# A change to a kernel

A Trainium2 kernel in Tile. Each change is traced through the code before it is run; then its result is given, and at the end why.

## The inputs

The reference program's inputs, by name, type and shape:

~~~text
L0_attn_x: float32 [16, 512, 128]
L0_attn_Wq: float32 [128, 128]
L0_attn_Wk: float32 [128, 32]
L0_attn_Wv: float32 [128, 32]
L0_attn_Wo: float32 [128, 128]
L0_ffn_Win: float32 [128, 64]
L0_ffn_bin_: float32 [64]
L0_ffn_W1: float32 [64, 16]
L0_ffn_b1: float32 [64, 16]
L0_ffn_W2: float32 [64, 16]
L0_ffn_b2: float32 [64]
L0_ffn_Wout: float32 [64, 128]
L0_ffn_bout: float32 [128]
L1_attn_W_toP: float32 [128, 64]
L1_attn_W_U: float32 [128, 64, 4]
L1_attn_W_F: float32 [128, 64]
L1_attn_W_V: float32 [64, 4]
L1_attn_W_lam: float32 [64, 64]
L1_attn_B_mat: float32 [64, 64]
L1_attn_C_mat: float32 [64, 64]
L1_attn_W_fromP: float32 [64, 128]
L1_ffn_gate_w: float32 [8, 128]
L1_ffn_w1: float32 [8, 128, 512]
L1_ffn_w2: float32 [8, 512, 128]
~~~

## The kernel

This version passes the check below. Parts that the changes do not touch are left out, as marked.

~~~python
from contextlib import ExitStack
import concourse.bass as bass
import concourse.tile as tile
from concourse import mybir
from concourse.masks import make_causal_mask, make_identity
from concourse._compat import with_exitstack
F32 = mybir.dt.float32
U32 = mybir.dt.uint32
BF16 = mybir.dt.bfloat16
F16 = mybir.dt.float16
AF = mybir.ActivationFunctionType
ALU = mybir.AluOpType
AX = mybir.AxisListType
P = 128
S = 512
NT = S // P
D = 128
M = 64
MH = M // 2
NI = 4
NV = 4
HD = 8
NR = 4
NG = 4
NH = NR * NG
NQP = 10
NKP = 3
MXR = 96
E = 8
F = 512
NF = F // P
CAP = 128
GB = 8
IN, OUT = 38, 8
LATE = 28
AHEAD = 5
EPS = 1e-5
NEG = -1.0e30
LOWEST = -3.0e38
# ... lines 40 to 49 left out
):
    nc = tc.nc
    B = x_in.shape[0]
    PSUM = bass.MemoryType.PSUM
    const = ctx.enter_context(tc.tile_pool(name="const", bufs=1))
    x = []
    for b in range(B):
        xt = const.tile([P, NT, D], F32, name=f"x{b}")
        x.append(xt)
    def load(b):
        nc.sync.dma_start(out=x[b], in_=x_in[b].rearrange("(c p) d -> p c d", p=P))
    load(0)
    xnd = [tc.dram_tile([S, D], F32, name=f"xnd{b}") for b in range(B)]
    ident = const.tile([P, P], F32, name="ident")
    make_identity(nc, ident)
    mhalf = const.tile([P, NT], F32, name="mhalf")
    nc.gpsimd.memset(mhalf, -0.5)
    gate_sb = const.tile([E, D], F32, name="gate_sb")
    gateT = const.tile([D, E], F32, name="gateT")
    NG2 = B // GB
    scores = [const.tile([P, NT, GB, E], F32, name=f"scores{g}") for g in range(NG2)]
    tokT = [const.tile([CAP, GB * E], F32, name=f"tokT{g}") for g in range(NG2)]
    tokI = [const.tile([CAP, GB * E], U32, name=f"tokI{g}") for g in range(NG2)]
    gainT = [const.tile([CAP, GB * E], F32, name=f"gainT{g}") for g in range(NG2)]
    with ExitStack() as ph:
        cst = ph.enter_context(tc.tile_pool(name="p1_const", bufs=1))
        small = ph.enter_context(tc.tile_pool(name="p1_small", bufs=4))
        w2p = ph.enter_context(tc.tile_pool(name="p1_w2", bufs=2))
        w1p = ph.enter_context(tc.tile_pool(name="p1_w1", bufs=1))
        vap = ph.enter_context(tc.tile_pool(name="p1_va", bufs=4))
        hp = ph.enter_context(tc.tile_pool(name="p1_h", bufs=5))
        ptp = ph.enter_context(tc.tile_pool(name="p1_pt", bufs=2))
        mm = ph.enter_context(tc.tile_pool(name="p1_mm", bufs=2, space=PSUM))
        avp = ph.enter_context(tc.tile_pool(name="p1_av", bufs=1, space=PSUM))
        kap = ph.enter_context(tc.tile_pool(name="p1_ka", bufs=1, space=PSUM))
        scp = ph.enter_context(tc.tile_pool(name="p1_sc", bufs=2, space=PSUM))
        stp = ph.enter_context(tc.tile_pool(name="p1_st", bufs=2, space=PSUM))
        qkp = ph.enter_context(tc.tile_pool(name="qk", bufs=1))
        rtp = ph.enter_context(tc.tile_pool(name="rt", bufs=1))
        center = cst.tile([D, D], F32, name="center")
        nc.vector.tensor_scalar_add(center, ident, -1.0 / D)
        win = cst.tile([D, 2, NI, MH], F32, name="win")
        binc = cst.tile([P, 2], F32, name="binc")
        kw1 = cst.tile([P, 2, NV], F32, name="kw1")
        kb1 = cst.tile([P, 2, NV], F32, name="kb1")
        kw2 = cst.tile([P, 2, NV], F32, name="kw2")
        def inner(dst, src):
            for half in range(2):
                rows = src[half * MH : (half + 1) * MH, :]
                nc.scalar.dma_start(out=dst[:, half, :], in_=rows.rearrange("m (i v) -> i m v", i=NI))
        for half in range(2):
# ... lines 101 to 103 left out
        for half in range(2):
# ... lines 105 to 108 left out
        kb2 = cst.tile([P, 1], F32, name="kb2")
        nc.gpsimd.memset(kb2, 0.0)
        wout = cst.tile([P, D], F32, name="wout")
        for half in range(2):
# ... lines 113 to 116 left out
        bout = cst.tile([1, D], F32, name="bout")
        nc.scalar.dma_start(out=bout, in_=bout_in.unsqueeze(0))
        nc.scalar.dma_start(out=gate_sb, in_=gate_in)
        rbias = cst.tile([P, 2, NV], F32, name="rbias")
        w2d = cst.tile([P, 2, NV, MH], F32, name="w2d")
        eye4 = cst.tile([P, MH], F32, name="eye4")
        ones = cst.tile([1, P], F32, name="ones1")
        onec = cst.tile([P, 1], F32, name="onec")
        kcr = cst.tile([1, D], F32, name="kcr")
        kcst = cst.tile([P, D], F32, name="kcst")
        KR = NR * HD
        wq = cst.tile([D, NH, HD], F32, name="wq")
        nc.sync.dma_start(out=wq, in_=wq_in.rearrange("k (h d) -> k h d", d=HD))
        wk = cst.tile([D, 2, NR, HD], F32, name="wk")
        nc.sync.dma_start(out=wk[:, 0, :, :], in_=wk_in.rearrange("k (h d) -> k h d", d=HD))
        wv = cst.tile([D, KR], F32, name="wv")
        nc.sync.dma_start(out=wv, in_=wv_in)
        wo = cst.tile([D, D], F32, name="wo")
        nc.sync.dma_start(out=wo, in_=wo_in)
        rope = cst.tile([P, 2, S], F32, name="rope")
# ... lines 137 to 140 left out
        wqr = cst.tile([D, NH, HD], F32, name="wqr")
        identb = cst.tile([P, P], BF16, name="identb")
        causal = cst.tile([P, S], BF16, name="causal")
        below = cst.tile([P, S], BF16, name="below")
        own = causal[:, S - P : S]
        QP = [qkp.tile([P, NG, S], BF16, name=f"qp{i}", tag=f"qp{i}") for i in range(NQP)]
        KP = [qkp.tile([P, NR, S], BF16, name=f"kp{i}", tag=f"kp{i}") for i in range(NKP)]
        ROWS = slice(0, MXR + 3)
        def packed(b):
            return [QP[(NR * b + r) % NQP] for r in range(NR)], KP[b % NKP]
        wlam = cst.tile([P, P], F32, name="wlam")
# ... lines 152 to 155 left out
        wf = cst.tile([D, M], F32, name="wf")
        nc.sync.dma_start(out=wf, in_=wf_in)
        lbias = cst.tile([P, 1], F32, name="lbias")
        wb = cst.tile([D, M], F32, name="wb")
        wx = cst.tile([D, D], F32, name="wx")
        wc = cst.tile([P, D], F32, name="wc")
        ph.enter_context(tc.manual_schedule(engines={
            mybir.EngineType.PE, mybir.EngineType.Activation, mybir.EngineType.DVE, mybir.EngineType.Pool}))
        def step(g):
            return g is not None and next(g, g) is not g
        def run(g):
            while step(g):
                pass
        MOST = {"pe": 1.5, "dve": 1.15, "act": 0.85, "pool": 1.45}
        room, paced, now = dict(MOST), [False], [0]
        def need(**work):
            while paced[0] and any(w > room[e] for e, w in work.items()):
                yield
            for e, w in work.items():
                room[e] -= w
        def take(**work):
            for e, w in work.items():
                room[e] -= w
        def refill():
            now[0] += 1
            room.update(MOST)
        held, kan_held = [0], [0]
        def bank(shape, dtype, name, work=0.0):
            while held[0] == 2 or (paced[0] and work > room["pe"]):
                yield
            room["pe"] -= work
            held[0] += 1
            return mm.tile(shape, dtype, name=name, tag="mm")
        def freed():
            held[0] -= 1
        def together(*gs):
            got, live = [None] * len(gs), list(enumerate(gs))
            while live:
                left = []
                for i, g in live:
# ... lines 196 to 204 left out
        def norm(xt, name="kan_xT", pool=None, whole=False):
            st = small.tile([P, NT, 6], F32, name="ln_st")
            mv = small.tile([P, NT, 2], F32, name="ln_mv")
            for c in range(NT):
                if c % 2 == 0:
                    yield from need(dve=0.55)
                nc.vector.bn_stats(out=st[:, c, :], in_=xt[:, c, :])
            yield
            yield from need(dve=0.6, pool=1.4)
            for c in range(NT):
                nc.vector.bn_aggr(out=mv[:, c, :], in_=st[:, c, :])
            rstd = small.tile([P, NT], F32, name="ln_rstd")
            nc.gpsimd.tensor_scalar_add(rstd, mv[:, :, 1], EPS)
            nc.gpsimd.tensor_tensor(rstd, rstd, mhalf, ALU.pow)
            yield
            yield
            yield
            xl = w2p.tile([P, NT, D], F32, name="kan_x")
            if whole:
                for c in range(NT):
                    if c % 2 == 0:
                        yield from need(dve=0.85)
                    nc.vector.tensor_scalar(xl[:, c, :], xt[:, c, :], mv[:, c, 0:1], rstd[:, c : c + 1],
                                            ALU.subtract, ALU.mult)
            else:
                yield from need(dve=0.8)
                nc.vector.tensor_mul(xl, xt, rstd.unsqueeze(2).to_broadcast([P, NT, D]))
            yield
            yield
            xT = yield from turned(xl, name, pool or w2p)
            return xl, xT
        def turned(src, name, pool):
            ps = yield from bank([P, NT, P], F32, "ps_t", 0.55)
            for c in range(NT):
                nc.tensor.transpose(ps[:, c, :], src[:, c, :], ident)
            yield
            dst = pool.tile([P, S], F32, name=name)
            take(act=0.6)
            nc.scalar.copy(dst, ps.rearrange("p c q -> p (c q)"))
            freed()
            yield
            yield
            return dst
        def kan(b):
            _, xT = yield from norm(x[b])
            while kan_held[0]:
                yield
            kan_held[0] = 1
            sk = []
            for half in range(2):
                ps = yield from bank([P, S], F32, "ps_s", 0.9)
                nc.tensor.matmul(ps, lhsT=win[:, half, :, :].rearrange("d i m -> d (i m)"), rhs=xT,
                                 start=True, stop=True)
                yield
                sh = w2p.tile([P, S], F32, name="kan_s")
                take(act=0.6)
                nc.scalar.copy(sh, ps)
                freed()
                sk.append(sh)
            yield
            pg = kap.tile([P, S], F32, name="ps_kg")
            hs = []
            begin = now[0]
            U = 2 * NV
            for t in range(U + 1):
                while now[0] < begin + 3 * t // 2:
                    yield
                four = t in (U // 2, U)
                work = {"act": 0.8} if t < U else {}
                if four:
                    work["pe"] = 1.0
                if t == 1:
                    work["pool"] = 1.25
                yield from need(**work)
                if four:
                    for half, v, h in hs:
                        o = half * M + v % 2 * MH
                        nc.tensor.matmul(pg[o : o + MH, :], lhsT=w2d[:, half, v, :], rhs=h,
                                         start=(t < U), stop=(t == U))
                    hs = []
                if t < U:
                    half, v = t // 2 % 2, t // 4 * 2 + t % 2
                    h = hp.tile([P, S], F32, name="kan_h")
                    nc.scalar.activation(h, sk[half], AF.Relu, bias=rbias[:, half, v : v + 1],
                                         scale=kw1[:, half, v : v + 1])
                    hs.append((half, v, h))
                if t == 1:
                    nc.gpsimd.tensor_tensor(x[b], x[b], kcst.unsqueeze(1).to_broadcast([P, NT, D]), ALU.add)
                yield
            gT = hp.tile([P, S], F32, name="kan_h")
            take(act=0.6)
            nc.scalar.copy(gT, pg)
            kan_held[0] = 0
            yield
            po = yield from bank([P, NT, D], F32, "ps_ko", 0.9)
            for c in range(NT):
                nc.tensor.matmul(po[:, c, :], lhsT=gT[:, bass.ts(c, P)], rhs=wout, start=True, stop=True)
            yield
            take(dve=0.7)
            nc.vector.tensor_add(x[b], po, x[b])
            freed()
            yield
        def parts(r, dst, copies, **work):
            yield from need(**work)
            copies(dst[:, 0, :], r)
            yield
            yield from need(pool=1.15)
            nc.gpsimd.tensor_tensor(r, r, dst[:, 0, :], ALU.subtract)
            yield
            yield from need(**work)
            copies(dst[:, 1, :], r)
            yield
            yield from need(pool=1.3)
            nc.gpsimd.tensor_tensor(dst[:, 2, :], r, dst[:, 1, :], ALU.subtract)
            yield
        def spread(part, heads, name):
            scr = tc.dram_tile([3, HD, heads, S], BF16, name=name)
            for i in range(3):
                nc.sync.dma_start(out=scr[i].rearrange("d h t -> h d t"), in_=part[:, i, :])
            return scr
        def attn_in(b, st):
            _, xT = yield from norm(x[b])
            ka = w1p.tile([KR, S], F32, name="rope_ka")
            kb = w1p.tile([KR, S], F32, name="rope_kb")
            ta = w1p.tile([P, S], F32, name="rope_a")
            tb = w1p.tile([P, S], F32, name="rope_b")
            qpart = w1p.tile([P, 3, S], BF16, name="qpart")
            kpart = w1p.tile([KR, 3, S], BF16, name="kpart")
            pa = yield from bank([P, S], F32, "ps_pa", 0.9)
            nc.tensor.matmul(pa, lhsT=wq.rearrange("k h d -> k (h d)"), rhs=xT, start=True, stop=True)
            yield
            take(dve=0.7)
            nc.vector.tensor_mul(ta, pa, rope[:, 0, :])
            freed()
            pb = yield from bank([P, S], F32, "ps_pb", 0.9)
            nc.tensor.matmul(pb, lhsT=wqr.rearrange("k h d -> k (h d)"), rhs=xT, start=True, stop=True)
            yield
            take(dve=0.7)
# ... lines 343 to 362 left out
            va = vap.tile([P, NT, NR, 32], F32, name="va")
# ... lines 364 to 368 left out
            def keys():
                yield from need(pool=1.25)
                nc.gpsimd.tensor_tensor(ka, ka, kb, ALU.add)
                yield
                yield from parts(ka, kpart, nc.scalar.copy, act=0.6)
# ... lines 374 to 377 left out
            N = 3 * HD
# ... lines 379 to 390 left out
        def centered(ps, w):
            ps = ps[:, 0 : w.shape[1]]
            nc.tensor.matmul(ps, lhsT=center, rhs=w, start=True, stop=True)
            nc.vector.tensor_copy(w, ps)
        def center_win():
            psc = yield from bank([P, 2 * NI * MH], F32, "ps_kc0")
            centered(psc, win.rearrange("d a i m -> d (a i m)"))
            freed()
# ... lines 399 to 447 left out
        def kan_in(b):
            if b not in begun_in:
                begun_in.add(b)
                yield from kan(b)
                through.add(b)
            while b not in through:
                yield
        def forward():
            for b in range(2, B):
                if filling[0]:
                    yield from kan_in(b)
        def stage_in(b, st):
            late = b in through
            yield from kan_in(b)
            for _ in range(LATE if late and b > 2 else 0):
                yield
            yield from attn_in(b, st)
        BANKS = [(3, (0,)), (3, (1,)), (3, (2,)), (3, (3,)), (2, (0,)), (2, (1,)), (2, (2,)), (2, (3,)),
                 (1, (0, 1)), (1, (2, 3)), (0, (0, 1, 2, 3))]
        def in_bank(ps, gs):
            return ps.rearrange("p (u w) -> p u w", w=S // len(gs))
        def maxima(b, st):
            qp, kp = packed(b)
            for half in range(2):
                maxs = w2p.tile([P, NT, NH // 2], F32, name="maxs")
                for r in (2 * half, 2 * half + 1):
                    for c, gs in BANKS:
                        n = (c + 1) * P
                        v = in_bank(scp.tile([P, S], F32, name="ps_sc"), gs)
# ... lines 477 to 495 left out
        def max_rows(b, half, maxs):
            H2 = NH // 2
            yield from need(dve=0.45)
            ms = w2p.tile([P, NT, 3, H2], BF16, name="ms")
            r = w2p.tile([P, NT, H2], F32, name="ms_r")
            nc.vector.tensor_scalar_mul(ms[:, :, 0, :], maxs, -1.0)
            nc.vector.scalar_tensor_tensor(r, in0=maxs, scalar=-1.0, in1=ms[:, :, 0, :],
                                           op0=ALU.mult, op1=ALU.subtract)
            yield
            yield from need(dve=0.45)
            nc.vector.tensor_copy(ms[:, :, 1, :], r)
            nc.vector.tensor_sub(ms[:, :, 2, :], r, ms[:, :, 1, :])
            yield
            yield
            pm = yield from bank([3 * H2, NT, P], BF16, "ps_m", 0.3)
            for c in range(NT):
                nc.tensor.transpose(pm[:, c, :], ms[:, c, :, :].rearrange("p i h -> p (i h)"), identb)
            yield
            mr = w2p.tile([3 * H2, S], BF16, name="mr")
            take(dve=0.4)
            nc.vector.tensor_copy(mr, pm.rearrange("p c q -> p (c q)"))
            freed()
            scr = tc.dram_tile([3, H2, S], BF16, name=f"ms{b}_{half}")
            nc.sync.dma_start(out=scr.rearrange("i h t -> (i h) t"), in_=mr)
            for k in range(2):
                nc.sync.dma_start(out=packed(b)[0][2 * half + k][MXR : MXR + 3, :, :],
                                  in_=scr[:, k * NG : (k + 1) * NG, :])
            yield
        OFF = [0, 512, 896, 1152]
        def weights(b, st):
            qp, kp = packed(b)
            st["pt"] = {}
            for r in range(NR):
                pt = ptp.tile([P, NG, 1280], F32, name="pt")
                st["pt"][r] = pt
                for c, gs in BANKS:
                    c = NT - 1 - c
                    n = S - c * P
                    v = in_bank(stp.tile([P, S], F32, name="ps_st"), gs)
# ... lines 535 to 545 left out
        def outputs(b, st, r):
            pt, va, y = st["pt"].pop(r), st["va"], st["y"]
            yield
            po = avp.tile([P, S], F32, name="ps_av")
# ... lines 550 to 560 left out
            oT = w2p.tile([P, NT, P], F32, name="oT")
# ... lines 562 to 569 left out
            rd = small.tile([P, NT, NG, 1], F32, name="rden")
# ... lines 571 to 576 left out
        def stage_out(b, st):
            while len(st["out"]) < NR:
                yield
            yT = yield from turned(st["y"].rearrange("p c r g d -> p c (r g d)"), "yT", w1p)
            po = yield from bank([P, NT, D], F32, "ps_o", 0.9)
            for c in range(NT):
                nc.tensor.matmul(po[:, c, :], lhsT=yT[:, bass.ts(c, P)], rhs=wo, start=True, stop=True)
            yield
            take(dve=0.7)
            nc.vector.tensor_add(x[b], po, x[b])
            freed()
            yield
            yield from kan(b)
            yield from gated(0, b)
        scored = [0, 0]
        routed = set()
        done = [0]
        hurry = [False]
        def gated(k, b):
            xn, xT = yield from norm(x[b], whole=True)
            nc.sync.dma_start(out=xnd[b].rearrange("(c p) d -> p c d", p=P), in_=xn)
            ps = yield from bank([P, NT, E], F32, "ps_g", 0.9)
            for c in range(NT):
                nc.tensor.matmul(ps[:, c, :], lhsT=xT[:, bass.ts(c, P)], rhs=gateT, start=True, stop=True)
            yield
            take(dve=0.2)
            nc.vector.tensor_copy(scores[b // GB][:, :, b % GB, :], ps)
            freed()
            scored[k] += 1
            yield
        def routing(k, g):
            while scored[k] < (g + 1) * GB:
                yield
            N = GB * E
            sc3 = scores[g].rearrange("p c b e -> p (c b) e")
            mx = rtp.tile([P, NT * GB], F32, name="mx")
            probs = rtp.tile([P, NT, N], F32, name="probs")
# ... lines 614 to 621 left out
            sm = rtp.tile([P, NT * GB], F32, name="sm")
            nc.vector.tensor_reduce(sm, pr3, AX.X, ALU.add)
            nc.vector.reciprocal(sm, sm)
            nc.vector.tensor_mul(pr3, pr3, sm.unsqueeze(2).to_broadcast(wide))
            yield
            yield
            ps = yield from bank([N, NT, P], F32, "ps_p")
            for c in range(NT):
                nc.tensor.transpose(ps[:, c, :], probs[:, c, :], ident)
            yield
            wk = rtp.tile([N, S], F32, name="wk")
            nc.vector.tensor_copy(wk, ps.rearrange("n c q -> n (c q)"))
            freed()
            gain = rtp.tile([N, CAP], F32, name="gain")
            tok = rtp.tile([N, CAP], U32, name="tok")
            for i in range(CAP // 8):
                m8 = gain[:, bass.ts(i, 8)]
                for op in range(3):
                    yield from need(dve=0.75)
                    if op == 0:
                        nc.vector.max(out=m8, in_=wk)
                    elif op == 1:
                        nc.vector.max_index(tok[:, bass.ts(i, 8)], m8, wk)
                    else:
                        nc.vector.match_replace(out=wk, in_to_replace=m8, in_values=wk, imm_value=-1.0)
                    yield
                    if not hurry[0]:
                        yield
                        yield
                        yield
            tokf = rtp.tile([N, CAP], F32, name="tokf")
            nc.vector.tensor_copy(tokf, tok)
            yield
            ps = yield from bank([P, 2, N], F32, "ps_r")
            nc.tensor.transpose(ps[:, 0, :], tokf, ident[0:N, 0:N])
            nc.tensor.transpose(ps[:, 1, :], gain, ident[0:N, 0:N])
            yield
            nc.vector.tensor_copy(tokI[g], ps[:, 0, :])
            nc.vector.tensor_copy(tokT[g], ps[:, 0, :])
            nc.vector.tensor_scalar_mul(gainT[g], ps[:, 1, :], 0.5)
            freed()
            routed.add((k, g))
            yield
        final = [(NR * (B - 1) + r) % NQP for r in range(NR)]
        mw1, mw2, xgs, xins = [], [], [], []
        def expert_weights():
            homes = [f"qp{i}" for i in range(NQP) if i not in final]
            homes += [f"kp{i}" for i in range(NKP) if i != (B - 1) % NKP]
            for e in range(0, E, 2):
                w1 = qkp.tile([D, 2, F], F32, name=f"mw1_{e}", tag=homes[e])
                w2 = qkp.tile([P, 2, NF, D], F32, name=f"mw2_{e}", tag=homes[e + 1])
                for i in range(2):
                    nc.sync.dma_start(out=w1[:, i, :], in_=mw1_in[e + i])
                    nc.sync.dma_start(out=w2[:, i, :, :], in_=mw2_in[e + i].rearrange("(c p) d -> p c d", p=P))
                    mw1.append(w1[:, i, :])
                    mw2.append(w2[:, i, :, :])
        order = [(k, b, e) for k in range(2) for b in range(B) for e in range(E)]
        begun, fetched, moved = [0], [0], [0]
        def fetch():
            for i, (k, b, e) in enumerate(order):
                g, n = b // GB, (b % GB) * E + e
                while (k, g) not in routed or i >= moved[0] + 2 * E or taken[0] < NR * (B - 1) + min(i // E, 1) + 1:
                    yield
                if i in (0, E):
                    xgs.append(qkp.tile([CAP, E, D], F32, name=f"xg{i}", tag=f"qp{final[i // E]}"))
                nc.gpsimd.indirect_dma_start(
                    out=xgs[i // E % 2][:, e, :], out_offset=None, in_=xnd[b],
                    in_offset=bass.IndirectOffsetOnAxis(ap=tokI[g][:, n : n + 1], axis=0),
                )
                fetched[0] += 1
                yield
        def dispatch():
            while taken[0] < NR * B:
                yield
            for i, (k, b, e) in enumerate(order):
                while i >= fetched[0] or i > begun[0] + AHEAD:
                    yield
                if i in (0, E):
                    xins.append(qkp.tile([D, E, CAP], F32, name=f"xin{i}", tag=f"qp{final[2 + i // E]}"))
                ps = yield from bank([D, CAP], F32, "ps_x")
                nc.tensor.transpose(ps, xgs[i // E % 2][:, e, :], ident)
                yield
                copy = nc.vector.tensor_copy if e % 2 else nc.scalar.copy
                copy(xins[i // E % 2][:, e, :], ps)
                freed()
                moved[0] += 1
        def experts():
            mo = ptp.tile([P, 10, S], F32, name="mo", tag="pt")
            hs = [mo[:, i, :].rearrange("p (f j) -> p f j", f=NF) for i in range(4)]
            rest = [mo[:, 4, bass.ts(i, D)] for i in range(4)]
            def half(i, dtype):
                return mo[:, i // 2, i % 2 * (S // 2) : (i % 2 + 1) * (S // 2)].bitcast(dtype)
            sels = [half(14 + i, BF16) for i in range(4)]
            yes = [half(i, BF16)[:, 0 : 3 * D].rearrange("p (i d) -> p i d", i=3) for i in (12, 13, 18, 19)]
            iota = half(10, F16)
            nc.gpsimd.iota(mo[:, 6, :], pattern=[[1, S]], base=0, channel_multiplier=0,
                           allow_small_or_imprecise_dtypes=True)
            nc.gpsimd.tensor_copy(iota, mo[:, 6, :])
            line, acc = [None] * 4, None
            sides.append(dispatch())
            while begun[0] < len(order) or any(line):
                now = None
                if begun[0] < moved[0]:
                    i = begun[0]
                    now = order[i] + (i % 4,)
                    k, b, e, u = now
                    begun[0] += 1
                    pst = scp.tile([P, NF, CAP], F32, name="ps_h", tag="ps_sc")
                    for f in range(NF):
                        nc.tensor.matmul(pst[:, f, :], lhsT=mw1[e][:, bass.ts(f, P)],
                                         rhs=xins[i // E % 2][:, e, :], start=True, stop=True)
                    nc.scalar.activation(hs[u], pst, AF.Gelu)
                if line[2]:
                    u = line[2][-1]
                    nc.scalar.copy(yes[u][:, 1, :], rest[u])
                yield
                if line[1]:
                    k, b, e, u = line[1]
                    g, n = b // GB, (b % GB) * E + e
                    nc.vector.tensor_scalar(sels[u], iota, tokT[g][:, n : n + 1], None, ALU.is_equal)
                    py = stp.tile([CAP, D], F32, name="ps_y", tag="ps_st")
                    for f in range(NF):
                        nc.tensor.matmul(py, lhsT=hs[u][:, f, :], rhs=mw2[e][:, f, :],
                                         start=(f == 0), stop=(f == NF - 1))
                    nc.scalar.activation(yes[u][:, 0, :], py, AF.Copy, scale=gainT[g][:, n : n + 1])
                if line[2]:
                    v = line[2][-1]
                    nc.vector.tensor_sub(yes[v][:, 2, :], rest[v], yes[v][:, 1, :])
                yield
                if line[1]:
                    nc.vector.scalar_tensor_tensor(rest[u], in0=py, scalar=gainT[g][:, n : n + 1],
                                                   in1=yes[u][:, 0, :], op0=ALU.mult, op1=ALU.subtract)
                if line[3]:
                    k, b, e, u = line[3]
                    if e == 0:
                        acc = avp.tile([P, NT, D], F32, name="acc", tag="ps_av")
                    for c in range(NT):
                        for w in range(3):
                            nc.tensor.matmul(acc[:, c, :], lhsT=sels[u][:, bass.ts(c, P)], rhs=yes[u][:, w, :],
                                             start=(e == 0 and c == 0 and w == 0), stop=(e == E - 1 and w == 2),
                                             skip_group_check=True)
                    if e == E - 1:
                        nc.vector.tensor_add(x[b], acc, x[b])
                        if k == 0:
                            done[0] += 1
                        else:
                            nc.sync.dma_start(out=out[b].rearrange("(c p) d -> p c d", p=P), in_=x[b])
                yield
                line = [now] + line[:3]
        def folded():
            tmp = w2p.tile([P, 2, M, 4], F32, name="wu", tag="kan_s")
            wu, wvb = tmp[:, 0, :, :], tmp[:, 1, :, :]
            nc.sync.dma_start(out=wu, in_=wu_in)
            nc.sync.dma_start(out=wvb.rearrange("p m a -> p (m a)"),
                              in_=wvv_in.rearrange("m a -> (m a)").partition_broadcast(P))
            tm2 = w2p.tile([P, S], F32, name="wtmp", tag="oT")
            weff, bmat, cmat, cT = (tm2[:, bass.ts(i, M)] for i in range(4))
            wfrom, weffT = tm2[:, 2 * P : 3 * P], tm2[:, 3 * P : 4 * P]
            nc.sync.dma_start(out=weff, in_=wtop_in)
            nc.sync.dma_start(out=bmat[0:M, :], in_=bmat_in)
            nc.sync.dma_start(out=cmat[0:M, :], in_=cmat_in)
            nc.sync.dma_start(out=wfrom[0:M, :], in_=wfrom_in)
            for _ in range(4):
                yield
            nc.vector.tensor_mul(wu, wu, wvb)
            ws = wvb.rearrange("p m a -> p (m a)")[:, 0:M]
            nc.vector.tensor_reduce(ws, wu, AX.X, ALU.add)
            nc.vector.tensor_add(weff, weff, ws)
            yield
            ps = yield from bank([P, 4, P], F32, "ps_w")
            nc.tensor.transpose(ps[0:M, 0, :], weff, ident)
            nc.tensor.transpose(ps[0:M, 1, 0:M], cmat[0:M, :], ident[0:M, 0:M])
            nc.tensor.matmul(ps[:, 2, 0:1], lhsT=wlam, rhs=onec, start=True, stop=True)
            yield
            nc.vector.tensor_copy(weffT[0:M, :], ps[0:M, 0, :])
            nc.vector.tensor_copy(cT[0:M, :], ps[0:M, 1, 0:M])
            nc.vector.tensor_scalar_mul(lbias, ps[:, 2, 0:1], 0.25)
            freed()
            yield
            ps = yield from bank([P, 4, P], F32, "ps_w2")
            nc.tensor.matmul(ps[:, 0, 0:M], lhsT=weffT[0:M, :], rhs=bmat[0:M, :], start=True, stop=True)
            nc.tensor.matmul(ps[:, 1, :], lhsT=weffT[0:M, :], rhs=wfrom[0:M, :], start=True, stop=True)
            nc.tensor.matmul(ps[0:M, 2, :], lhsT=cT[0:M, :], rhs=wfrom[0:M, :], start=True, stop=True)
            yield
            nc.vector.tensor_copy(wb, ps[:, 0, 0:M])
            nc.vector.tensor_copy(wx, ps[:, 1, :])
            for a in range(2):
                nc.vector.tensor_copy(wc[a * M : (a + 1) * M, :], ps[0:M, 2, :])
            freed()
            yield
        def recurrence(pair):
            half = [slice(a * M, (a + 1) * M) for a in range(2)]
            rows = (2 * pair, 2 * pair + 1)
            xTs = yield from together(*(norm(x[b], f"rope_{'ab'[a]}", w1p, True) for a, b in enumerate(rows)))
            xTs = [xT for _, xT in xTs]
            pf = yield from bank([P, S], F32, "ps_f")
            for a in range(2):
                nc.tensor.matmul(pf[half[a], :], lhsT=wf, rhs=xTs[a], start=True, stop=True)
            yield
            fg = w2p.tile([P, S], F32, name="fg", tag="kan_s")
            nc.scalar.activation(fg, pf, AF.Tanh, scale=0.5)
            freed()
            yield
            pl = yield from bank([P, S], F32, "ps_l")
            nc.tensor.matmul(pl, lhsT=wlam, rhs=fg, start=True, stop=True)
            yield
            lam = w2p.tile([P, S], F32, name="lam", tag="oT")
            nc.scalar.activation(lam, pl, AF.Tanh, bias=lbias, scale=0.25)
            freed()
            yield
            nc.vector.tensor_scalar(lam, lam, 0.5, 0.5, ALU.mult, ALU.add)
            pu = yield from bank([P, S], F32, "ps_u")
            for a in range(2):
                nc.tensor.matmul(pu[half[a], :], lhsT=wb, rhs=xTs[a], start=True, stop=True)
            yield
            s = w2p.tile([P, S], F32, name="s", tag="y")
            nc.vector.tensor_tensor_scan(s, lam, pu, 0.0, ALU.mult, ALU.add)
            freed()
            yield
            def leave(a, b):
# ... lines 842 to 854 left out
        def recurrences():
            while scored[0] < B:
                yield
            for pair in range(B // 2):
                while done[0] < 2 * pair + 2:
                    yield
                yield from recurrence(pair)
# ... lines 862 to 864 left out
        sides = []
        TURNS = NR * len(BANKS)
        def turn():
            urgent[:] = [g for g in urgent if step(g)]
            sides[:] = [g for g in sides if step(g)]
            refill()
        def finish(*gs):
            pace, paced[0] = paced[0], False
            while any(g in sides for g in gs):
                turn()
            paced[0] = pace
        run(center_win())
        first = stage_in(0, sts[0])
        for _ in range(8):
# ... lines 879 to 881 left out
        for _ in range(12):
# ... lines 883 to 889 left out
        for b in range(-1, B):
# ... lines 891 to 899 left out
            if b >= 0:
                sts[b]["y"] = w2p.tile([P, NT, NR, NG, HD], F32, name="y")
                sts[b]["out"] = []
            for i in range(TURNS):
# ... lines 904 to 907 left out
                if b > 0 and i == OUT:
                    sides.append(stage_out(b - 1, sts[b - 1]))
                if b + 4 < B and i == IN:
                    ins[b + 4] = stage_in(b + 4, sts[b + 4])
                    sides.append(ins[b + 4])
                turn()
            step(mxs)
            if b >= 0:
                urgent.append(outputs(b, sts[b], NR - 1))
            if b >= 0 and b + 2 < B:
                finish(ins[b + 2])
        hurry[0], paced[0] = True, False
        while len(sts[B - 1]["out"]) < NR:
            turn()
        sides.append(stage_out(B - 1, sts[B - 1]))
        sides.append(recurrences())
        main = experts()
        while step(main):
            turn()
_INS = [
    "L0_attn_x", "L0_attn_Wq", "L0_attn_Wk", "L0_attn_Wv", "L0_attn_Wo",
# ... lines 929 to 934 left out
_OUTS = [((16, 512, 128), "float32")]
# ... lines 936 to 938 left out
    half = HD // 2
# ... lines 940 to 949 left out
def kernel(**inputs):
# ... lines 951 to 959 left out
    for name, a in given.items():
        arrays[f"in_{name}_dram"] = a
        args.append(nc.dram_tensor(f"in_{name}_dram", a.shape, _mybir.dt.from_np(a.dtype), kind="ExternalInput").ap())
    for i, (shape, dtype) in enumerate(_OUTS):
        dt = _mybir.dt.from_np(_np.dtype(dtype))
        args.append(nc.dram_tensor(f"out_{i}_dram", shape, dt, kind="ExternalOutput").ap())
# ... lines 966 to 971 left out
~~~

## The check

Each version is built for the chip and then run in the instruction-level simulator with its race detector on. The run must end, and the outputs must be finite and agree with the reference within bounds. A version can fail by a data race, a semaphore race, a deadlock, NaN or inf, wrong values, a read of memory that it has not written, or a refusal by the build. The simulator fills memory that was never written with NaN and refuses most reads of bytes that still belong to an earlier tile. Tile gives a tile its slot at its first write; tiles of one tag take their slots in the order in which the code first writes them, while other ready work may be reordered; a deadlock over slots is found when the kernel is built.

## Change 1, to the kernel above

~~~diff
--- before.py
+++ after.py
@@ -33,7 +33,8 @@
 GB = 8
 IN, OUT = 38, 8
 LATE = 28
-AHEAD = 5
+EP = 4
+AHEAD = 4
 EPS = 1e-5
 NEG = -1.0e30
 LOWEST = -3.0e38
@@ -179,7 +180,10 @@
         def refill():
             now[0] += 1
             room.update(MOST)
-        held, kan_held = [0], [0]
+        def rest(turns):
+            for _ in range(turns if hurry[0] else 0):
+                yield
+        held, kan_held, kans, hurry = [0], [0], [2 * B], [False]
         def bank(shape, dtype, name, work=0.0):
             while held[0] == 2 or (paced[0] and work > room["pe"]):
                 yield
@@ -219,6 +223,7 @@
             yield
             yield
             yield
+            yield from rest(1)
             xl = w2p.tile([P, NT, D], F32, name="kan_x")
             if whole:
                 for c in range(NT):
@@ -230,6 +235,7 @@
                 yield from need(dve=0.8)
                 nc.vector.tensor_mul(xl, xt, rstd.unsqueeze(2).to_broadcast([P, NT, D]))
             yield
+            yield from rest(2)
             yield
             xT = yield from turned(xl, name, pool or w2p)
             return xl, xT
@@ -243,31 +249,32 @@
             nc.scalar.copy(dst, ps.rearrange("p c q -> p (c q)"))
             freed()
             yield
+            yield from rest(1)
             yield
             return dst
         def kan(b):
             _, xT = yield from norm(x[b])
-            while kan_held[0]:
-                yield
-            kan_held[0] = 1
             sk = []
             for half in range(2):
                 ps = yield from bank([P, S], F32, "ps_s", 0.9)
                 nc.tensor.matmul(ps, lhsT=win[:, half, :, :].rearrange("d i m -> d (i m)"), rhs=xT,
                                  start=True, stop=True)
                 yield
-                sh = w2p.tile([P, S], F32, name="kan_s")
+                sh = w2p.tile([P, S], F32, name=f"kan_s{half}")
                 take(act=0.6)
                 nc.scalar.copy(sh, ps)
                 freed()
                 sk.append(sh)
-            yield
+                yield
+            while kan_held[0]:
+                yield
+            kan_held[0] = 1
             pg = kap.tile([P, S], F32, name="ps_kg")
             hs = []
             begin = now[0]
             U = 2 * NV
             for t in range(U + 1):
-                while now[0] < begin + 3 * t // 2:
+                while now[0] < begin + 15 * t // 8:
                     yield
                 four = t in (U // 2, U)
                 work = {"act": 0.8} if t < U else {}
@@ -295,6 +302,7 @@
             take(act=0.6)
             nc.scalar.copy(gT, pg)
             kan_held[0] = 0
+            kans[0] -= 1
             yield
             po = yield from bank([P, NT, D], F32, "ps_ko", 0.9)
             for c in range(NT):
@@ -309,10 +317,10 @@
             copies(dst[:, 0, :], r)
             yield
             yield from need(pool=1.15)
+            nc.gpsimd.tensor_tensor(dst[:, 1, :], r, dst[:, 0, :], ALU.subtract)
+            yield
+            yield from need(pool=1.15)
             nc.gpsimd.tensor_tensor(r, r, dst[:, 0, :], ALU.subtract)
-            yield
-            yield from need(**work)
-            copies(dst[:, 1, :], r)
             yield
             yield from need(pool=1.3)
             nc.gpsimd.tensor_tensor(dst[:, 2, :], r, dst[:, 1, :], ALU.subtract)
@@ -325,7 +333,7 @@
         def attn_in(b, st):
             _, xT = yield from norm(x[b])
             ka = w1p.tile([KR, S], F32, name="rope_ka")
-            kb = w1p.tile([KR, S], F32, name="rope_kb")
+            kb = w1p.tile([KR, S], F32, name="rope_kb", tag="yT")
             ta = w1p.tile([P, S], F32, name="rope_a")
             tb = w1p.tile([P, S], F32, name="rope_b")
             qpart = w1p.tile([P, 3, S], BF16, name="qpart")
@@ -511,7 +519,7 @@
             for c in range(NT):
                 nc.tensor.transpose(pm[:, c, :], ms[:, c, :, :].rearrange("p i h -> p (i h)"), identb)
             yield
-            mr = w2p.tile([3 * H2, S], BF16, name="mr")
+            mr = w1p.tile([3 * H2, S], BF16, name="mr")
             take(dve=0.4)
             nc.vector.tensor_copy(mr, pm.rearrange("p c q -> p (c q)"))
             freed()
@@ -591,7 +599,6 @@
         scored = [0, 0]
         routed = set()
         done = [0]
-        hurry = [False]
         def gated(k, b):
             xn, xT = yield from norm(x[b], whole=True)
             nc.sync.dma_start(out=xnd[b].rearrange("(c p) d -> p c d", p=P), in_=xn)
@@ -625,6 +632,7 @@
             nc.vector.tensor_mul(pr3, pr3, sm.unsqueeze(2).to_broadcast(wide))
             yield
             yield
+            yield from rest(2)
             ps = yield from bank([N, NT, P], F32, "ps_p")
             for c in range(NT):
                 nc.tensor.transpose(ps[:, c, :], probs[:, c, :], ident)
@@ -652,6 +660,7 @@
             tokf = rtp.tile([N, CAP], F32, name="tokf")
             nc.vector.tensor_copy(tokf, tok)
             yield
+            yield from rest(2)
             ps = yield from bank([P, 2, N], F32, "ps_r")
             nc.tensor.transpose(ps[:, 0, :], tokf, ident[0:N, 0:N])
             nc.tensor.transpose(ps[:, 1, :], gain, ident[0:N, 0:N])
@@ -675,7 +684,17 @@
                     nc.sync.dma_start(out=w2[:, i, :, :], in_=mw2_in[e + i].rearrange("(c p) d -> p c d", p=P))
                     mw1.append(w1[:, i, :])
                     mw2.append(w2[:, i, :, :])
-        order = [(k, b, e) for k in range(2) for b in range(B) for e in range(E)]
+        order, behind = [], None
+        for k in range(2):
+            for b in range(B):
+                for e in range(EP):
+                    order.append((k, b, e))
+                    if behind:
+                        order.append(behind + (EP + e,))
+                behind = k, b
+        order.extend(behind + (e,) for e in range(EP, E))
+        def by_product(k, b, e):
+            return e < EP or (k, b) == (1, B - 1)
         begun, fetched, moved = [0], [0], [0]
         def fetch():
             for i, (k, b, e) in enumerate(order):
@@ -685,7 +704,7 @@
                 if i in (0, E):
                     xgs.append(qkp.tile([CAP, E, D], F32, name=f"xg{i}", tag=f"qp{final[i // E]}"))
                 nc.gpsimd.indirect_dma_start(
-                    out=xgs[i // E % 2][:, e, :], out_offset=None, in_=xnd[b],
+                    out=xgs[i // E % 2][:, i % E, :], out_offset=None, in_=xnd[b],
                     in_offset=bass.IndirectOffsetOnAxis(ap=tokI[g][:, n : n + 1], axis=0),
                 )
                 fetched[0] += 1
@@ -693,18 +712,24 @@
         def dispatch():
             while taken[0] < NR * B:
                 yield
-            for i, (k, b, e) in enumerate(order):
-                while i >= fetched[0] or i > begun[0] + AHEAD:
+            for i in range(0, len(order), 2):
+                while i + 1 >= fetched[0] or i > begun[0] + AHEAD:
                     yield
                 if i in (0, E):
                     xins.append(qkp.tile([D, E, CAP], F32, name=f"xin{i}", tag=f"qp{final[2 + i // E]}"))
-                ps = yield from bank([D, CAP], F32, "ps_x")
-                nc.tensor.transpose(ps, xgs[i // E % 2][:, e, :], ident)
-                yield
-                copy = nc.vector.tensor_copy if e % 2 else nc.scalar.copy
-                copy(xins[i // E % 2][:, e, :], ps)
-                freed()
-                moved[0] += 1
+                own = kans[0] == 0
+                if own:
+                    ps = kap.tile([D, 2, CAP], F32, name="ps_x", tag="ps_kg")
+                else:
+                    ps = yield from bank([D, 2, CAP], F32, "ps_x")
+                for j in range(2):
+                    nc.tensor.transpose(ps[:, j, :], xgs[i // E % 2][:, i % E + j, :], ident)
+                yield
+                copy = nc.vector.tensor_copy if i % 4 else nc.scalar.copy
+                copy(xins[i // E % 2][:, i % E : i % E + 2, :], ps)
+                if not own:
+                    freed()
+                moved[0] += 2
         def experts():
             mo = ptp.tile([P, 10, S], F32, name="mo", tag="pt")
             hs = [mo[:, i, :].rearrange("p (f j) -> p f j", f=NF) for i in range(4)]
@@ -717,7 +742,18 @@
             nc.gpsimd.iota(mo[:, 6, :], pattern=[[1, S]], base=0, channel_multiplier=0,
                            allow_small_or_imprecise_dtypes=True)
             nc.gpsimd.tensor_copy(iota, mo[:, 6, :])
-            line, acc = [None] * 4, None
+            ye = ptp.tile([P, 10, S], F32, name="ye", tag="pt")
+            sums, line, acc = {}, [None] * 4, None
+            def back(k, b):
+                for _ in range(6):
+                    yield
+                if k == 0:
+                    nc.sync.dma_start(out=x[b], in_=sums.pop((k, b)).rearrange("(c p) d -> p c d", p=P))
+                    for _ in range(9):
+                        yield
+                    done[0] += 1
+                else:
+                    nc.sync.dma_start(out=out[b], in_=sums.pop((k, b)))
             sides.append(dispatch())
             while begun[0] < len(order) or any(line):
                 now = None
@@ -729,47 +765,61 @@
                     pst = scp.tile([P, NF, CAP], F32, name="ps_h", tag="ps_sc")
                     for f in range(NF):
                         nc.tensor.matmul(pst[:, f, :], lhsT=mw1[e][:, bass.ts(f, P)],
-                                         rhs=xins[i // E % 2][:, e, :], start=True, stop=True)
+                                         rhs=xins[i // E % 2][:, i % E, :], start=True, stop=True)
                     nc.scalar.activation(hs[u], pst, AF.Gelu)
-                if line[2]:
+                prod = [work is not None and by_product(*work[:3]) for work in line]
+                if prod[2]:
                     u = line[2][-1]
                     nc.scalar.copy(yes[u][:, 1, :], rest[u])
                 yield
                 if line[1]:
                     k, b, e, u = line[1]
                     g, n = b // GB, (b % GB) * E + e
-                    nc.vector.tensor_scalar(sels[u], iota, tokT[g][:, n : n + 1], None, ALU.is_equal)
+                    if prod[1]:
+                        nc.vector.tensor_scalar(sels[u], iota, tokT[g][:, n : n + 1], None, ALU.is_equal)
                     py = stp.tile([CAP, D], F32, name="ps_y", tag="ps_st")
                     for f in range(NF):
                         nc.tensor.matmul(py, lhsT=hs[u][:, f, :], rhs=mw2[e][:, f, :],
                                          start=(f == 0), stop=(f == NF - 1))
-                    nc.scalar.activation(yes[u][:, 0, :], py, AF.Copy, scale=gainT[g][:, n : n + 1])
-                if line[2]:
+                    yu = yes[u][:, 0, :] if prod[1] else ye[:, b % 2 * NG + e - EP, 0:D]
+                    nc.scalar.activation(yu, py, AF.Copy, scale=gainT[g][:, n : n + 1])
+                if prod[2]:
                     v = line[2][-1]
                     nc.vector.tensor_sub(yes[v][:, 2, :], rest[v], yes[v][:, 1, :])
                 yield
-                if line[1]:
+                if prod[1]:
                     nc.vector.scalar_tensor_tensor(rest[u], in0=py, scalar=gainT[g][:, n : n + 1],
                                                    in1=yes[u][:, 0, :], op0=ALU.mult, op1=ALU.subtract)
-                if line[3]:
+                if prod[3]:
                     k, b, e, u = line[3]
+                    last = E - 1 if (k, b) == (1, B - 1) else EP - 1
                     if e == 0:
                         acc = avp.tile([P, NT, D], F32, name="acc", tag="ps_av")
                     for c in range(NT):
                         for w in range(3):
                             nc.tensor.matmul(acc[:, c, :], lhsT=sels[u][:, bass.ts(c, P)], rhs=yes[u][:, w, :],
-                                             start=(e == 0 and c == 0 and w == 0), stop=(e == E - 1 and w == 2),
+                                             start=(e == 0 and c == 0 and w == 0), stop=(e == last and w == 2),
                                              skip_group_check=True)
+                    if e == last:
+                        nc.vector.tensor_add(x[b], acc, x[b])
+                        if last < E - 1:
+                            sums[k, b] = tc.dram_tile([S, D], F32, name=f"sum{k}_{b}")
+                            to = sums[k, b].rearrange("(c p) d -> p c d", p=P)
+                        else:
+                            to = out[b].rearrange("(c p) d -> p c d", p=P)
+                        nc.sync.dma_start(out=to, in_=x[b])
+                if line[1] and not prod[1]:
+                    k, b, e, u = line[1]
+                    nc.gpsimd.indirect_dma_start(
+                        out=sums[k, b], out_offset=bass.IndirectOffsetOnAxis(ap=tokI[g][:, n : n + 1], axis=0),
+                        in_=yu, in_offset=None, compute_op=ALU.add,
+                    )
                     if e == E - 1:
-                        nc.vector.tensor_add(x[b], acc, x[b])
-                        if k == 0:
-                            done[0] += 1
-                        else:
-                            nc.sync.dma_start(out=out[b].rearrange("(c p) d -> p c d", p=P), in_=x[b])
+                        sides.append(back(k, b))
                 yield
                 line = [now] + line[:3]
         def folded():
-            tmp = w2p.tile([P, 2, M, 4], F32, name="wu", tag="kan_s")
+            tmp = w2p.tile([P, 2, M, 4], F32, name="wu", tag="kan_s0")
             wu, wvb = tmp[:, 0, :, :], tmp[:, 1, :, :]
             nc.sync.dma_start(out=wu, in_=wu_in)
             nc.sync.dma_start(out=wvb.rearrange("p m a -> p (m a)"),
@@ -818,9 +868,11 @@
             for a in range(2):
                 nc.tensor.matmul(pf[half[a], :], lhsT=wf, rhs=xTs[a], start=True, stop=True)
             yield
-            fg = w2p.tile([P, S], F32, name="fg", tag="kan_s")
+            fg = w2p.tile([P, S], F32, name="fg", tag="kan_s0")
             nc.scalar.activation(fg, pf, AF.Tanh, scale=0.5)
             freed()
+            yield
+            yield
             yield
             pl = yield from bank([P, S], F32, "ps_l")
             nc.tensor.matmul(pl, lhsT=wlam, rhs=fg, start=True, stop=True)
@@ -922,7 +974,7 @@
         sides.append(stage_out(B - 1, sts[B - 1]))
         sides.append(recurrences())
         main = experts()
-        while step(main):
+        while step(main) or sides:
             turn()
 _INS = [
     "L0_attn_x", "L0_attn_Wq", "L0_attn_Wk", "L0_attn_Wv", "L0_attn_Wo",
~~~

### Trace

1. Hunks in order.
- Constants: `EP = 4`, `AHEAD` 5 to 4.
- `rest(turns)` generator, with `kans = [2*B]` and `hurry` moved up. `rest` is used in `norm`, `turned` and `routing`.
- `kan`: tags `kan_s0`/`kan_s1`, `kan_held` taken later, pace 15t/8, and `kans` counted down.
- `parts`: the middle piece moves to Pool.
- `kb` takes tag `yT`; `mr` moves to `w1p`.
- `order` interleaved; `fetch` slot is `i % E`; `dispatch` moves pairs, with a `ps_kg` bank once `kans` is 0.
- `experts`: tile `ye` on tag `pt`, DRAM `sums`, scatter-add, `back`.
- `folded`/`fg` tags, two yields, and the tail `while step(main) or sides`.

2. Names. `experts` binds its own `rest` list and `dispatch` its own `own`. Both are local, so `yield from rest(1)` in `norm` still reaches the outer function. `hurry` is bound once, before any generator runs. Closed.

3. `parts`. `dst1 = r - dst0` is rounded to bf16 on write, then `r = r - dst0`, then `dst2 = r - dst1`. The three pieces are as before. All operands are in SBUF, so Pool may take them.

4. Space, in bytes per partition, from printed tiles.
- const: x 16*2048 = 32768, scores 2048, tok/gain 1536, ident 512, gate_sb 512, mhalf and gateT 64, in all 37440.
- p1_const: 15872 (rope 4096, win and w2d 1024 each, causal and below 1024 each, the rest small).
- small: 224*4 = 896.
- w2: kan_x, kan_xT, kan_s0, kan_s1, oT, y at 2048 each, plus 448, twice: 25472.
- w1: yT, ka, a, b 8192, qpart and kpart 6144, mr 1024: 15360.
- va 8192, h 10240, pt 40960, qk 13*4096 = 53248, rt 4864.
- Total 212544. The Trainium skill (SBUF page) gives about 208 KiB usable, about 212,800. That leaves about 300.

The change adds 4096 for `kan_s`, takes 2048 for `kb` and 1024 for `mr`, net +1024. Unseen tiles could alter this, but printed ones fit.

5. Order list. k=0, b=0 gives indices 0..3; each later b gives 8, so k=0 ends at 123. Index 124 is (1,0,0), 125 is (0,15,4), and 131 is (0,15,7). The total is 4 + 31*8 + 4 = 256, even, so pairs never run off the end.

6. Does a scatter meet a missing `sums[k,b]`? (0,0,3) is index 3 and (0,0,4) index 5. When 5 is in `line[1]`, 3 is in `line[3]`, and `if prod[3]` comes first in that section. For later b the distance is 3, so e=3 was handled an iteration earlier. A bubble only lengthens the gap. `g, n` and `yu` come from the same iteration's `line[1]` branch, and `k, b, e, u = line[1]` is unpacked again. Closed.

7. Does the k=1 routing overwrite `tokI[g]` before a k=0 scatter reads it? `routing(1,0)` needs `scored[1] >= 8`, so recurrences of b 0..7, so `done[0] >= 8`. `done` rises in `back`, appended after the e=7 scatter. g=1 needs 16 the same way. The circle at index 124 also opens: (1,0,0) needs only `done` 8, while (0,15,4..7) lie behind it, and `routing(1,1)` is first needed at 124+64 = 188, past 131. No deadlock.

8. Scatter-adds of one b overlap in rows. The DMA page warns that an accumulate beside another access of the same bytes loses data. All four name `out=sums[k, b]`, a tracked DRAM tile, following the `dma_start` that seeds it, so each waits for the former. `back` reads after them in code order. Inside one DMA, indices must be unique: `match_replace` strikes each found value, so each expert's 128 tokens are distinct; equal values inside one group of eight rest on `max_index`, as the gather already did. Compute during DMA is issued from Pool, as that page requires.

9. `acc`: starts only at e=0, c=0, w=0, clearing the whole bank; the other columns then overwrite. Stop is e=3, or e=7 for (1,15), whose products are all by matmul. Scatter experts never touch it, and consecutive groups do not overlap with `bufs=1`.

10. `ye` is [P,10,S] = 20480, equal to `pt`. Rows are `b % 2 * 4 + e - 4`, 0..7. Slots: `mo` takes one, `ye` the other, after the last `pt` readers were issued. A row is rewritten two batches later, behind its DMA. `yu` is fully written by ACT first.

11. `dispatch`: pair i, i+1 waits for both fetches. Columns `i % E : i % E + 2` are 0..7. `moved` is at most `begun + 6`, below the 16 held by two buffers. `ps_x` is [128,2,128], 1 KiB in one bank; transposes do not accumulate. The `ps_kg` path opens at `kans == 0`: 16 input kans plus 16 in `stage_out` = 32, counted after `gT` is issued. Its copy is issued before the next tile is written.

12. `kb` on tag `yT`, one slot: can the two lives cross in issue order, where engines are manually ordered? `yT` is written soon after i=8 and read a few turns later. A late `stage_in` starts at 38, waits 28, and reaches i=22 of the next block; about ten turns of `norm` and the projections put `kb` near 36..40, read by the `keys` add. The next `yT` comes about ten turns later. Without the delay, `kan` takes a similar time. The printed timing keeps them apart; `attn_in` is partly left out.

13. `kan` now writes both `kan_s` tiles before waiting on `kan_held`. Two kans fit in two slots; would a third block ACT ahead of the first one's activations? In steady state `stage_out` holds about 25..40, and an input kan started at 38 holds 5..20 of the next block, so two at most. At start-up kans 0, 1 and `forward`'s 2 could come close; those lines are left out. A suspicion only.

14. `mr` is written and sent in one turn, so one slot suffices. `fg` comes after all kans, since `recurrences` waits for `scored[0] == B`. The tail loop drains `back(1,14)`, and every printed side generator ends.

15. Weighing: no printed line fails. The riskiest new access is the scatter-add into `sums`, closed by the tracked tile and the seed in the `prod[3]` block. Residual risks, in order, are a slot deadlock from `kan_s`/`yT` timing and the space margin of about 300 bytes. The forecast is a pass.

Verdict before the run: it passes the check (chance of passing: 71 in 100).

### Result

The version deadlocked.

~~~text
DeadlockException: Deadlock detected!
Tile mw1_0_11851 (needed by I-11853, InstDMACopy from kernel.py::683) is waiting for a slot of tag 'qp4' of pool 'qk' (bufs=1); all of that tag's slots are held by qp4_219.
Tile mw2_0_11852 (needed by I-11854, InstDMACopy from kernel.py::684) is waiting for a slot of tag 'qp5' of pool 'qk' (bufs=1); all of that tag's slots are held by qp5_220.
Tile mw1_6_11869 (needed by I-11871, InstDMACopy from kernel.py::683) is waiting for a slot of tag 'kp1' of pool 'qk' (bufs=1); all of that tag's slots are held by kp1_226.
Tile mw1_2_11857 (needed by I-11859, InstDMACopy from kernel.py::683) is waiting for a slot of tag 'qp6' of pool 'qk' (bufs=1); all of that tag's slots are held by qp6_221.
Tile mw2_2_11858 (needed by I-11860, InstDMACopy from kernel.py::684) is waiting for a slot of tag 'qp7' of pool 'qk' (bufs=1); all of that tag's slots are held by qp7_222.
Tile mw2_6_11870 (needed by I-11872, InstDMACopy from kernel.py::684) is waiting for a slot of tag 'kp2' of pool 'qk' (bufs=1); all of that tag's slots are held by kp2_227.
Tile mw1_4_11863 (needed by I-11865, InstDMACopy from kernel.py::683) is waiting for a slot of tag 'qp8' of pool 'qk' (bufs=1); all of that tag's slots are held by qp8_223.
Tile mw2_4_11864 (needed by I-11866, InstDMACopy from kernel.py::684) is waiting for a slot of tag 'qp9' of pool 'qk' (bufs=1); all of that tag's slots are held by qp9_224.
Tile yT_10716 (needed by I-10717, InstTensorCopy from kernel.py::249) is waiting for a slot of tag 'yT' (without tag= or offset=, a tile's tag is its name) of pool 'p1_w1' (bufs=1); all of that tag's slots are held by rope_kb_10539.
If the tiles on a line above must be live at the same time, raise bufs= for their tag or give some of them another tag.
  line 1018, in kernel: with _tile.TileContext(nc) as tc:
~~~

## Trying a fix

`yT_10716` waits in `turned` (line 249, ACT) for the one `yT` slot, held by `rope_kb_10539`. The change put `kb` there with `tag="yT"`; step 12's timing does not keep the lives apart. An undelayed `stage_in` starts at 38, spends about 36 turns in the slower `kan` and 10 in `norm`, so `kb` comes near 42 and `yT` near 10 of the next block, before the `keys` add. Likely Pool work ahead of that add needs an ACT copy queued behind `yT`: a circle. The `mw1`/`mw2` lines follow from it. `kb` needs its own slot, 2048 bytes, against about 300 spare in step 4. `kan_s1` can pay: one slot suffices if `kan_held` is taken before half 1, while half 0 still runs early. Sharing `kan_xT` instead would crowd two busy slots.

~~~diff
--- before.py
+++ after.py
@@ -257,9 +257,13 @@
             sk = []
             for half in range(2):
+                while half and kan_held[0]:
+                    yield
+                if half:
+                    kan_held[0] = 1
                 ps = yield from bank([P, S], F32, "ps_s", 0.9)
                 nc.tensor.matmul(ps, lhsT=win[:, half, :, :].rearrange("d i m -> d (i m)"), rhs=xT,
                                  start=True, stop=True)
                 yield
-                sh = w2p.tile([P, S], F32, name=f"kan_s{half}")
+                sh = (w1p if half else w2p).tile([P, S], F32, name=f"kan_s{half}")
                 take(act=0.6)
                 nc.scalar.copy(sh, ps)
@@ -267,7 +271,4 @@
                 sk.append(sh)
                 yield
-            while kan_held[0]:
-                yield
-            kan_held[0] = 1
             pg = kap.tile([P, S], F32, name="ps_kg")
             hs = []
@@ -334,5 +335,5 @@
             _, xT = yield from norm(x[b])
             ka = w1p.tile([KR, S], F32, name="rope_ka")
-            kb = w1p.tile([KR, S], F32, name="rope_kb", tag="yT")
+            kb = w1p.tile([KR, S], F32, name="rope_kb")
             ta = w1p.tile([P, S], F32, name="rope_a")
             tb = w1p.tile([P, S], F32, name="rope_b")
~~~

`kb` and `yT` no longer meet. `kan_s1` is written only after the former kan issued its last activation and cleared `kan_held`, so its single slot cannot form a circle. Space stays 212544: `kb` adds 2048, the second `kan_s1` slot gives 2048 back. New risk: a kan waiting for `kan_held` keeps its `kan_xT` unread for half 1, as the passing kernel did for both halves. Later faults in the scatter-add path may have been hidden. Chance of passing: 72 in 100.

The patched version passed the check.

The run passed, so the separate slot for `kb` cures the fault for the check; it was not run on a chip. The two parts of the patch, the slot for `kb` and the handling of `kan_s1`, were not tested apart. The patch gives up a part of the change: half 1 of `kan` again waits for `kan_held`, so only half 0 runs early. The try guessed at left-out lines for the circle over Pool. "near 42" and "near 10" are nominal turn counts that nothing measured.

## Why change 1 failed

The rule comes from the message and Tile: a slot frees only after every access of its tile, and `manual_schedule` keeps PE, Activation, DVE and Pool in written order. Had every access of `kb` stood before the write of `yT`, none could have waited on it through data or queue order alone. An access of `kb` that stands later closes a circle only where it waits for that write, directly or through work queued behind it; the printed lines do not show which wait closed the circle here. `stage_in` and `stage_out` are separate generators, and no printed flag orders `kb` against `yT`. Before the change, two tags made that overlap harmless.

On a chip. The build stops while the instructions are being ordered, so no program exists and nothing reaches a chip.

The trace in hindsight. Step 12 went wrong. It asked the right question, then closed on "The printed timing keeps them apart" from nominal turn counts, although `need` and `bank` can delay either generator.

Pool has 1.45 per turn, and `keys` with the new `parts` asks 1.25, 1.15, 1.15 and 1.3, so each takes its own turn. Two of those subtractions existed before; the one that writes `dst[:, 1, :]` is new. Within `keys` all three follow the add that reads `kb`, so they can delay that add only where another `parts` call draws on Pool before it. `norm` asks 1.4 and `kan` 1.25 from the same budget. `finish(ins[b + 2])` runs only at the end of block b, which allows `stage_in(b + 2)` to be alive when `stage_out(b - 1)` starts.

Step 15 did rank a `kan_s`/`yT` slot deadlock first among its residual risks, yet forecast a pass; its "no printed line fails" was false, since the printed `tag="yT"` is what makes `yT` wait for `kb`'s slot. Step 13's `kan_s` suspicion is not in the message. The patched version guards `kan_s1` with `kan_held` but still writes `kan_s0` before that wait.

To carry over. When a change puts tiles of two independently paced generators on one single-slot tag under `manual_schedule`, look for a flag or wait that places the first tile's last access before the second's first write. Nominal turn counts do not establish that order when `need` and `bank` can delay either side.
